# A change to a kernel

A Trainium2 kernel in raw Bass. Each change is traced through the code before it is run; then its result is given, and at the end why.

## The inputs

From the reference program:

~~~python
kernel_name = 'mk_flamingo_gated_d1_seqx_r8_9073a9'
~~~

The reference program's inputs, by name, type and shape:

~~~text
x: float32 [32, 64, 512]
ctx_4096: float32 [32, 64, 512]
g_xattn: float32 [1]
g_ffn: float32 [1]
L0_xattn_Wq: float32 [4096, 512]
L0_xattn_Wk: float32 [1024, 512]
L0_xattn_Wv: float32 [1024, 512]
L0_xattn_Wd: float32 [512, 4096]
L0_ffn_gate_w: float32 [1792, 512]
L0_ffn_gate_su: float32 [1792, 4]
L0_ffn_gate_sv: float32 [4, 512]
L0_ffn_up_w: float32 [1792, 512]
L0_ffn_up_su: float32 [1792, 4]
L0_ffn_up_sv: float32 [4, 512]
L0_ffn_down_w: float32 [512, 1792]
L0_ffn_down_su: float32 [512, 4]
L0_ffn_down_sv: float32 [4, 1792]
~~~

## The kernel

This version passes the check below. Parts that the changes do not touch are left out, as marked.

~~~python
from contextlib import ExitStack
import concourse.bass as bass
from concourse import mybir
F32 = mybir.dt.float32
F32R = mybir.dt.float32r
ALU = mybir.AluOpType
ACT = mybir.ActivationFunctionType
AX = mybir.AxisListType
P = 128
B, S, D = 32, 64, 512
T = B * S
TT = T // P
KC = D // P
HKV, G, DK = 8, 4, 128
C = 256
NCH = T // C
CB = C // S
CT = C // P
NU = HKV * NCH
HS = S // 2
NR = 2 * G
LR = S + HS
I = 1792
NJ = I // P
NP = 3 * NJ
R = 4
NTB = D // HS
SCALE = float(DK) ** -0.5
MASKED = -3.0e38
EPS = 1e-5
NB = 2
BT = T // (2 * NB)
NHP = HKV * G // 2
NV, NK = NCH, HKV // 2
Q0 = NV + NK
NQ = Q0 + NB * NHP
NW = NQ - NV
NF = NB * NJ
def bass_flamingo_gated_block(nc, x, ctx_t, g_xattn, g_ffn, w1, wq, wd, wf, sf_l, sf_r, out):
    with ExitStack() as es:
        flamingo(nc, es, x, ctx_t, g_xattn, g_ffn, w1, wq, wd, wf, sf_l, sf_r, out)
def flamingo(nc, es, x, ctx_t, g_xattn, g_ffn, w1, wq, wd, wf, sf_l, sf_r, out):
    base = 16512
    def at(kib, name, shape, dt=F32):
        return nc.alloc_sbuf_tensor_at(name, shape, dt, offset=base + int(kib * 1024))
    def sem(name):
        return es.enter_context(nc.semaphore(name))
    def f32(ap):
        return ap.bitcast(F32)
    def f32r(ap):
        return ap.bitcast(F32R)
    kd = nc.dram_tensor("k_scratch", [HKV, NCH, P, C], F32).ap()
    vd = nc.dram_tensor("v_scratch", [HKV, NCH, P, CT, DK], F32).ap()
    qd = nc.dram_tensor("q_scratch", [HKV, NCH, P, 2, CB, 2, S], F32).ap()
    ed = nc.dram_tensor("ffn_eff_scratch", [NP, P, D], F32).ap()
    td = nc.dram_tensor("x2_scratch", [TT // 2, 2, NTB, HS, NTB // 4, HS], F32).ap()
# ... lines 57 to 109 left out
    X = at(23, "X", [P, TT, D])
# ... lines 111 to 139 left out
    banks = es.enter_context(nc.psum_tensor("bank", [P, 8, 512], F32))
# ... lines 141 to 186 left out
    LOADS = [0, 1, 2, 3, *range(1, NCH)]
    E_GAP = (NV - 1, NV)
    E_AT = {q: m for m, q in enumerate(q for q in range(NQ) if q not in E_GAP)}
    E_MOVE = E_AT[NV + 1]
    STATS = {q: m for m, q in enumerate((0, 3, 5, 7, 11, 15, 19, 23))}
    APPLY, COLUMNS, X_SPLIT = ({q + n: m for q, m in STATS.items()} for n in range(1, 4))
    WD_FIRST = range(NQ - 8, NQ - 4)
    WV_ORDER = (0, 4, 3, 2, 1, 5, 6)
    def c_load(j):
        return j + 3 if j else 0
    def c_buffer(i):
        return c_raw[i % 2] if i else c_first
    def by_block(ap):
        return ap.rearrange("p k (b h s) -> p k h b s", h=2, s=HS)
    def rows_of(ap):
        return ap.rearrange("p k (b s) -> p k b s", s=HS)
    V_BUFFER = (0, 1, 0, 1, 0, 0, 0, 0)
    def v_stored(q):
        return V_BUFFER[:q].count(V_BUFFER[q])
    def wq_pair(w):
        n = (w - NK) % NHP
        return n // 2, n % 2
    def w_buffer(w):
        return w if w < 2 else 2 + w % 2
    def block_of(q):
        return (q - Q0) // NHP
    def result(q, e, half):
        if q < NV:
            return v_st[V_BUFFER[q]][:, 4 * e:4 * e + 4, half, :]
        if q < Q0:
            return kq[q % 2][:, e, :, half * P:(half + 1) * P]
        return q_st[q % 2][:, :, 2 * half:2 * half + 2, e, :]
    def split(q, ap):
        if q < Q0:
            return ap.rearrange("p (n c) -> p n c", n=4)
        return ap.rearrange("p (n c s) -> p n c s", n=4, c=2)
    NWD = NU // 4
    def second(u):
        return u % (NU // 2) // 4, 4 * (u // (NU // 2)) + u % 4
    def o_buffer(u):
        return 2 if u == 1 else u % 2
    def last_unit(m):
        return NU // 2 * (m // 4) + NU // 2 - 4 + m % 4
    NPAIR = NU // 2
    def output_bank(i):
        if i >= 2 * NU - 4:
            return 4 + i - (2 * NU - 4)
        if i == 2 * NU - 5:
            return 2
        if i < 2:
            return 1 - i
        return 6 if i % 4 == 1 else (3 * (i // 4) + i % 4 + (i % 4 == 0)) % 2 ^ 1
    def output_before(i):
        n = 3 * (i // 4) + (0, 0, 1, 2)[i % 4] - 2
        return 4 * (n // 3) + (0, 2, 3)[n % 3]
    def score_bank(u):
        return 5 if u in (1, 3) else u - 2 if u in (4, 5) else 6 + u % 2
    def prob_of(p):
        return prob[p % 2 if p >= 2 else 2 + p]
    def pt_of(p):
        return pt[p % 2 if p >= 2 else 2 + p]
    def key_block(u, half, b):
        at = b * S + half * HS if second(u)[1] < NCH // 2 else half * P + b * HS
        return k_sb[u % 2][:, at:at + HS]
    def value_bank(u):
        return 4 if u < 2 or u >= NU - 2 else 2
    def value_columns(u):
        return slice(u % 2 * G * S, (u % 2 + 1) * G * S)
    WD_LATE = {2 * k: (k, (0, 1)) for k in range(2, NWD)}
    WD_EARLY = {2 * k + 1: (k, (0, 1, 2, 3) if k == 1 else (2, 3)) for k in range(1, NWD)}
# ... lines 257 to 260 left out
    F_FIRST = NPAIR - 2
    def d_buffer(n):
        return 0 if n % 2 == 0 else 1 if n < 13 else 2
    def down_bank(n, k):
        return 4 + k % 4 if n < NF - 1 else (0, 1, 3, 4, 2, 5, 6, 7)[k]
    def ffn_tile(n, k):
        return 2 * (4 * (n // NJ) + k % 4) + k // 4
    block = es.enter_context(nc.Block())
    @block.sync
    def _(sp):
        def load_c(i):
            if 3 <= i < 6:
                sp.wait_ge(a_chi, i - 1)
                sp.wait_ge(c_split, i - 2)
            if i >= 6:
                sp.wait_ge(g_cl, 3 * (i - 4))
            sp.dma_start(c_buffer(i)[:, :, :], ctx_t[LOADS[i]]).then_inc(d_c[i % 2], 16)
        def store_k(c):
            for n in range(4):
                sp.wait_ge(a_k, 4 * c + n + 1)
                sp.dma_start(kd[:, c].rearrange("h p t -> p h t")[:, 2 * n:2 * n + 2, :],
                             k_st[:, 2 * n:2 * n + 2, :]).then_inc(d_ko[n], 16)
        def load_w1(part):
            i, j = W1_PARTS[part]
            to = wk_raw[:, i:j, :] if i < HKV else wv_raw[:, i - HKV:j - HKV, :]
            sp.dma_start(to, w1[i:j].rearrange("n p d -> p n d")).then_inc(d_w1[part], 16)
        def load_x(m):
            if m:
                sp.wait_ge(p_xt, 2 * m)
            sp.dma_start(x_st[:, :, :], x[2 * m:2 * m + 2].rearrange("n p d -> p n d")).then_inc(d_x, 16)
        def load_w(w):
            if w < 2:
                sp.wait_ge(v_wvl, 7)
                sp.wait_ge(d_vo[1], 16 * 2)
            elif w < 4:
                sp.wait_ge(p_p[3], NV)
            else:
                sp.wait_ge(g_wa, 3 * (w - 1))
            if w < NK:
                raw = w1[2 * w:2 * w + 2].rearrange("e p d -> p e d")
            else:
                g, ep = wq_pair(w)
                raw = wq[g][:, ep * 2 * D:(ep + 1) * 2 * D].rearrange("p (e d) -> p e d", e=2)
            sp.dma_start(w_raw[w_buffer(w)][:, :, :], raw).then_inc(d_wq[w % 2], 16)
        def load_lr(m):
            if m:
                sp.wait_ge(v_lr, 2 * m)
            if m == E_MOVE:
                sp.wait_ge(v_e, m)
            sp.dma_start(el_raw[m >= E_MOVE][:, :], sf_l[m]).then_inc(d_lr, 16)
            sp.dma_start(er_raw[m >= E_MOVE][:, :], sf_r[m]).then_inc(d_lr, 16)
        def load_e(m):
            if m:
                sp.wait_ge(v_e, m)
            if m == E_MOVE:
                sp.wait_ge(p_p[3], NV)
            sp.dma_start(e_raw[m >= E_MOVE][:, :], wf[m]).then_inc(d_e, 16)
        def store_e(m):
            sp.wait_ge(v_e, m + 1)
            sp.dma_start(ed[m], e_eff[:, :]).then_inc(d_eo, 16)
        def store_q(q):
            sp.wait_ge(a_c11, q + 1)
            sp.wait_ge(v_c22, q + 1)
            sp.wait_ge(v_c21, q + 1)
            sp.wait_ge(v_c12, q + 1)
            if q < NV:
                sp.dma_start(vd[:, q].rearrange("h p t d -> p h (t d)"),
                             v_st[V_BUFFER[q]][:, :, :, :].rearrange("p h t d -> p h (t d)")).then_inc(d_vo[V_BUFFER[q]], 16)
                return
            w = q - NV
            if w < NK:
                for e in range(2):
                    sp.dma_start(kd[2 * w + e, NCH // 2:].rearrange("a p t -> p a t"),
                                 kq[q % 2][:, e, :, :]).then_inc(d_kq[w % 2], 16)
                return
            b, (g, ep) = block_of(q), wq_pair(w)
            sp.dma_start(qd[g, 4 * b:4 * b + 4, :, ep].rearrange("a p c e s -> p a (c e s)"),
                         q_st[q % 2][:, :, :, :, :].rearrange("p a c e s -> p a (c e s)")).then_inc(d_qo[w % 2], 16)
        def load_wd(k):
            if k:
                sp.wait_ge(g_wd, 4 * k)
            sp.dma_start(wd_raw[:, :, :], wd[k % HKV].rearrange("p (e d) -> p e d", e=G)).then_inc(d_wd, 16)
        def load_X(n):
            sp.dma_start(X[:, 4 * n:4 * n + 4, :], x[4 * n:4 * n + 4].rearrange("n p d -> p n d")).then_inc(d_X, 16)
        def load_q_k(u):
            g, c = second(u)
            last = (c // 4) * NHP + 2 * g + 1
            if u >= 2:
                sp.wait_ge(p_st, u - 1)
            for n in (last - 1, last):
                sp.wait_ge(d_qo[n % 2], 16 * (n // 2 + 1))
            sp.dma_start(q_sb[u % 2][:, :, :, :, :].rearrange("p a c e s -> p (a c e s)"),
                         qd[g, c].rearrange("p a c e s -> p (a c e s)")).then_inc(d_q[u % 2], 16)
            sp.dma_start(k_sb[u % 2][:, :], kd[g, c]).then_inc(d_k[u % 2], 16)
        def load_v(u):
            g, c = second(u)
            if u >= 2:
                sp.wait_ge(p_o, u - 1)
            sp.dma_start(v_sb[u % 2][:, :, :], vd[g, c]).then_inc(d_v[u % 2], 16)
        sp.dma_start(c_first[:, :2, :], ctx_t[0][:, :2, :]).then_inc(d_c0, 16)
        load_w1(0)
        sp.dma_start(c_first[:, 2:, :], ctx_t[0][:, 2:, :]).then_inc(d_c1, 16)
        for part in range(1, 5):
            load_w1(part)
        load_c(1)
        for part in range(5, len(W1_PARTS)):
            load_w1(part)
        load_c(2)
        sp.dma_start(graw[:, 0:1], g_xattn[None, :].to_broadcast([P, 1])).then_inc(d_g, 16)
        sp.dma_start(graw[:, 1:2], g_ffn[None, :].to_broadcast([P, 1])).then_inc(d_g, 16)
        load_c(3)
        store_k(0)
        load_x(0)
        load_lr(0)
        load_e(0)
        load_c(4)
        store_k(1)
        load_c(5)
        store_k(2)
        store_k(3)
        def quad_dmas(q):
            w = q - NV
            m = E_AT[q] if q in E_AT else 0
            if q:
                store_q(q - 1)
            if m:
                store_e(m - 1)
                load_e(m)
            if q + 6 < len(LOADS):
                load_c(q + 6)
            if q in E_AT and m + 1 < NP:
                load_lr(m + 1)
            if q in (NV - 4, NV - 3):
                load_w(q - NV + 4)
            if w == 0:
                load_w(2)
            if 0 <= w and w + 3 < NW:
                load_w(w + 3)
            if q in COLUMNS and COLUMNS[q] < 7:
                load_x(COLUMNS[q] + 1)
        for q in range(NQ):
            if q == NQ - 2:
                load_q_k(2)
                load_q_k(3)
            quad_dmas(q)
            if q == NQ - 3:
                load_wd(1)
            if q == NQ - 1:
                load_q_k(4)
                load_q_k(5)
                store_q(q)
                store_e(NP - 1)
                load_v(2)
                load_v(3)
                load_q_k(6)
                load_q_k(7)
            if q == Q0 + NHP:
                sp.wait_ge(p_p[3], Q0 + NHP)
                load_wd(0)
            if q in range(Q0 + NHP + 1, Q0 + NHP + 3):
                load_X(q - Q0 - NHP - 1)
            if q == Q0 + NHP + 8:
                sp.wait_ge(v_xlo, 8)
                for n in range(4):
                    sp.wait_ge(d_ko[n], 16 * NCH // 2)
                sp.wait_ge(d_vo[0], 16 * V_BUFFER.count(0))
                sp.wait_ge(d_vo[1], 16 * V_BUFFER.count(1))
                for n in range(2):
                    sp.wait_ge(d_kq[n], 16 * NK)
                for u in range(2):
                    load_q_k(u)
                    load_v(u)
        def turn_columns(m):
            t = xt2[m >= 4]
            sp.wait_ge(v_xt2, m + 1)
            for a in range(4):
                sp.dma_start(td[m, :, :, :, a, :].rearrange("p b i j -> i (p b) j"),
                             t[a * HS:(a + 1) * HS, :, :].rearrange("i p (b j) -> i (p b) j", j=HS)).then_inc(d_xt2, 16)
            sp.wait_ge(d_xt2, 64 * (m + 1))
            if m:
                sp.wait_ge(v_x2lo, m if m <= 4 else 2 * m - 4)
            for n, (p, half) in enumerate(((1, 0), (0, 0), (0, 1), (1, 1))):
                sp.dma_start(xb2[:, n, :, :],
                             td[m, p, 8 * half:8 * half + 8].rearrange("(k b) i a j -> (b i) k (a j)", b=4)).then_inc(d_xb2, 16)
        def load_f(n):
            j = n % NJ
            if n:
                sp.wait_ge(g_fw, 3 * n)
            sp.dma_start(f_raw[:, :, :], ed[3 * j:3 * j + 2].rearrange("n p d -> p n d")).then_inc(d_f, 16)
        def load_down(n):
            if n:
                sp.wait_ge(g_dn, n)
            sp.dma_start(dn_raw[:, :], ed[3 * (n % NJ) + 2]).then_inc(d_dn, 16)
        for p in range(3, NPAIR):
# ... lines 455 to 459 left out
            if p == 4:
# ... lines 461 to 463 left out
                load_X(3)
            if p % 2 == 1 and p // 2 + 1 < NWD:
                load_wd(p // 2 + 1)
            if p == NPAIR - 4:
                sp.wait_ge(d_eo, 16 * NP)
                for n in range(2):
                    sp.wait_ge(d_qo[n], 16 * NB * NHP // 2)
# ... lines 471 to 493 left out
    def _(pe):
        def three_pass(to, pairs, start=True, stop=True, onto=False):
            n = 0
            for (ah, al), (bh, bl) in pairs:
                for a, b in ((ah, bh), (ah, bl), (al, bh)):
                    last = pe.matmul(to, a, b, start=(start and n == 0), stop=(stop and n == 3 * len(pairs) - 1),
                                     skip_group_check=onto)
                    n += 1
            return last
        def keys(c):
# ... lines 504 to 507 left out
            for h in range(HKV):
                to = bank[h // 2][:, (h % 2) * C:(h % 2 + 1) * C]
                if c == 0:
                    pe.wait_ge(v_wk, h + 1)
                if h % 2 == 0 and c:
                    pe.wait_ge(a_k, 4 * c + h // 2 - 3)
                pairs = [((wk_hi[:, h, k, :], wk_lo[:, h, k, :]), (c_hi[p][:, k, :], c_lo[p][:, k, :]))
                         for k in range(KC)]
                if c == 0 and h == 0:
                    pe.wait_ge(v_c0, 1)
                    three_pass(to, pairs[:2], stop=False)
# ... lines 519 to 524 left out
        def columns(m):
            for p in range(2):
                pe.wait_ge(a_xn, 2 * m + p + 1)
                if m:
                    pe.wait_ge(a_xt, 2 * m + p - 1)
                for k in range(KC):
                    last = pe.transpose(f32r(bank[4 + p][:, k * P:(k + 1) * P]), x_cols[:, p, k * P:(k + 1) * P],
                                        ident_r[:, :])
                last.then_inc(p_xt, 1)
        def effective(m):
            pe.wait_ge(v_lr, 2 * (m + 1))
            pe.wait_ge(a_lr, 2 * (m + 1))
            if m:
                pe.wait_ge(v_e, m)
            pe.matmul(bank[7][:, :], el[:96, :], er[:96, :], start=True, stop=True).then_inc(p_e, 1)
# ... lines 540 to 542 left out
        def product(q, n, to, a, b, onto=False):
            w, s = q - NV, q % 4
            if q < NV:
                pairs = [((cc[:, s, 0, b, k, :], cc[:, s, 1, b, k, :]), (wv_hi[:, a, k, :], wv_lo[:, a, k, :]))
                         for k in range(2)]
                out = bank[to][:, :]
            else:
                right = cc if q < Q0 else xc[block_of(q)]
                pairs = [((wa_hi[w % 2][:, a, k, :], wa_lo[w % 2][:, a, k, :]),
                          (right[:, :, 0, b, k, :], right[:, :, 1, b, k, :])) for k in range(2)]
                out = bank[to][:, :].rearrange("p (s t) -> p s t", s=4)
            three_pass(out, pairs, start=not onto, onto=onto).then_inc(p_p[n], 1)
        def quad(q):
            if q == 0:
                pe.wait_ge(v_wvl, 7)
                pe.wait_ge(a_k, 4 * NCH // 2 - 3)
            else:
                pe.wait_ge(a_c11, q)
            if q < NV:
                pe.wait_ge(a_ch, 3 * (q + 1))
                pe.wait_ge(g_cl, 3 * (q + 1))
            else:
                pe.wait_ge(a_wa, 3 * (q - NV + 1))
                pe.wait_ge(g_wa, 3 * (q - NV + 1))
            if q >= Q0:
                pe.wait_ge(a_xhi, 4 * (block_of(q) + 1))
                pe.wait_ge(v_xlo, 4 * (block_of(q) + 1))
            product(q, 1, 0, 0, 0)
            if q:
                pe.wait_ge(v_t2, q)
            else:
                pe.wait_ge(a_k, 4 * NCH // 2 - 2)
            product(q, 6, 1, 4, 4)
            if q:
                pe.wait_ge(v_c12, q)
            else:
                pe.wait_ge(a_k, 4 * NCH // 2 - 1)
            product(q, 5, 2, 3, 3)
            if q in COLUMNS:
                columns(COLUMNS[q])
            if q:
                pe.wait_ge(v_c21, q)
            else:
                pe.wait_ge(a_k, 4 * NCH // 2)
            product(q, 4, 3, 2, 6)
            pe.wait_ge(a_s1, q + 1)
            product(q, 2, 0, 1, 1, onto=True)
            pe.wait_ge(v_t1, q + 1)
            product(q, 7, 1, 5, 5, onto=True)
            if q in E_AT:
                effective(E_AT[q])
            pe.wait_ge(a_s5, q + 1)
            product(q, 3, 2, 6, 2, onto=True)
        def scores(u):
# ... lines 597 to 608 left out
            if u >= 8:
                pe.wait_ge(v_turn, u - 1)
            if u >= 8 and u % 2 == 0:
                pe.wait_ge(v_y, 2 * u - 10)
            columns = bank[score_bank(u)][:, :G * LR].rearrange("p (a e s) -> p a e s", a=2, e=2)
# ... lines 614 to 620 left out
        def weighted_values(u):
            pe.wait_ge(v_pt, u // 2 + 1)
            pe.wait_ge(d_v[u % 2], 16 * (u // 2 + 1))
            if u == 0:
                pe.wait_ge(v_turn, 4)
                pe.wait_ge(v_e, NP)
            elif u == 2:
                pe.wait_ge(v_turn, 6)
            if u and u % 2 == 0:
                pe.wait_ge(v_o, 2 * u)
            if u == NU - 2:
# ... lines 632 to 634 left out
            for half in range(2):
                for b in range(CB):
                    rows = slice(b * HS, (b + 1) * HS)
                    to = bank[value_bank(u) + b][:, value_columns(u)].rearrange("p (e s) -> p e s", e=G)
                    last = pe.matmul(to[:, :, half * HS:], v_sb[u % 2][rows, half, :],
                                     turned[rows, :, S:] if half else turned[rows, :, :S],
                                     start=not half, stop=bool(half), skip_group_check=True)
            last.then_inc(p_o, 1)
        def output(i):
# ... lines 644 to 654 left out
            elif i < 4:
                pe.wait_ge(v_y, i - 1)
            elif i < 2 * NU - 5 and i % 4 == 1:
                pe.wait_ge(v_turn, min((i + 7) // 2, NU - 2) + 1)
            elif i < 2 * NU - 5:
# ... lines 660 to 695 left out
        def ffn_product(n, number, to, a, b, onto=False):
            blk = n // NJ
            lo = x2_lo_last[:, :, 0] if blk == 1 and b == 6 else x2_lo[blk][:, :, b]
            three_pass(bank[to][:, :].rearrange("p (s t) -> p s t", s=4),
                       [((wf_hi[:, a, k, :], wf_lo[:, a, k, :]), (x2_hi[blk][:, :, b, k, :], lo[:, :, k, :]))
                        for k in range(2)], start=not onto, onto=onto).then_inc(p_f[number], 1)
        def gate_up(n):
            if n % NJ == 0:
# ... lines 704 to 766 left out
    def _(a):
        def chi(c):
            a.wait_ge(d_c[c % 2], 16 * ((c + 1) // 2))
            if c >= 2:
                a.wait_ge(p_k, 4 * (c - 1))
            a.activation(c_hi[c % 2][:, :, :], c_buffer(c)[:, :, :], ACT.Copy).then_inc(a_chi, 1)
        def wv_hi_of(n):
            k = WV_ORDER[n]
            if k < 3:
                part = {0: 0, 1: 2, 2: 6}[k]
                a.wait_ge(d_w1[5 + part // 2], 16)
                raw = wv_raw[:, part:part + 2, :]
            else:
                a.wait_ge(v_ws, 4)
                raw = wvs[:, k - 3, :, :]
            a.activation(wv_hi[:, k, :, :], raw, ACT.Copy).then_inc(a_wvh, 1)
        def keys_out(c):
            for n in range(4):
                a.wait_ge(p_k, 4 * c + n + 1)
                if c:
                    a.wait_ge(d_ko[n], 16 * c)
                a.activation(k_st[:, 2 * n:2 * n + 2, :], bank[n][:, :].rearrange("p (h t) -> p h t", h=2),
                             ACT.Copy).then_inc(a_k, 1)
                if 1 <= c <= 2 and 4 * (c - 1) + n < 7:
                    wv_hi_of(4 * (c - 1) + n)
        def c_combinations(j):
            s, raw = j % 4, by_block(c_buffer(c_load(j))[:, :, :])
            if j == 0:
                a.wait_ge(d_c0, 16)
                a.wait_ge(d_c1, 16)
            else:
                a.wait_ge(d_c[c_load(j) % 2], 16 * ((c_load(j) + 1) // 2))
            a.wait_ge(g_ct, 4 * (j + 1))
            if 1 <= j <= 3:
                a.wait_ge(p_k, 4 * NCH // 2)
                if j == 3:
                    for n in range(4):
                        a.wait_ge(d_ko[n], 16 * NCH // 2)
            if j >= 4:
                a.wait_ge(p_p[3], j - 3)
            a.activation(rows_of(cc[:, s, 0, 0:2, :, :].rearrange("p n k t -> p (n k) t")), raw[:, :, 0],
                         ACT.Copy).then_inc(a_ch, 1)
            a.activation(rows_of(cc[:, s, 0, 2, :, :]), raw[:, 2:, 1], ACT.Copy).then_inc(a_ch, 1)
            a.activation(cc[:, s, 0, 3:7, :, :], ct[:, :, :, :], ACT.Copy).then_inc(a_ch, 1)
        def apply1(m):
            a.wait_ge(g_nm, m + 1)
            for p in range(2):
                a.activation(x_st[:, p, :], x_st[:, p, :], ACT.Identity, bias=shift[:, p:p + 1],
                             scale=rstd[:, p:p + 1]).then_inc(a_xn, 1)
        def x_columns(m):
            a.wait_ge(p_xt, 2 * m + 1)
            if m:
                a.wait_ge(v_xlo, m)
            a.activation(xb[:, 1:3, :, :], bank[4][:, :].rearrange("p (n k t) -> p n k t", n=2, k=2),
                         ACT.Copy).then_inc(a_xt, 1)
            a.wait_ge(p_xt, 2 * m + 2)
            a.activation(xb[:, 0:4:3, :, :], bank[5][:, :].rearrange("p (n k t) -> p n k t", n=2, k=2),
                         ACT.Copy).then_inc(a_xt, 1)
        def x_hi(m):
            a.wait_ge(g_t, 4 * (m + 1))
            if m < 2:
                a.wait_ge(v_wvl, 7)
                a.wait_ge(p_k, 4 * NCH // 2)
                a.wait_ge(g_cl, 3)
            else:
                a.wait_ge(p_p[3], NV if m < 4 else Q0)
            a.activation(xc[m // 4][:, m % 4, 0, :, :, :], xb[:, 1:8, :, :], ACT.Copy).then_inc(a_xhi, 1)
        def left_hi(w):
            p, raw, sums = w % 2, w_raw[w_buffer(w)], ws[w_buffer(w)]
            a.wait_ge(d_wq[p], 16 * (w // 2 + 1))
            if w == 0:
                a.wait_ge(g_cl, 3 * NCH)
            elif w == 1:
                a.wait_ge(p_p[3], NV)
            else:
                a.wait_ge(p_p[3], NV + w - 1)
            a.activation(wa_hi[p][:, 0:2, :, :].rearrange("p n k d -> p (n k d)"), raw[:, 0, :],
                         ACT.Copy).then_inc(a_wa, 1)
            a.activation(wa_hi[p][:, 2, :, :].rearrange("p k d -> p (k d)"), raw[:, 1, D // 2:],
                         ACT.Copy).then_inc(a_wa, 1)
            a.wait_ge(g_s, 4 * (w + 1))
            a.activation(wa_hi[p][:, 3:7, :, :], sums[:, :, :, :], ACT.Copy).then_inc(a_wa, 1)
        def lr_hi(m):
            a.wait_ge(d_lr, 32 * (m + 1))
            if m:
                a.wait_ge(p_e, m)
            a.activation(el[:, :], el_raw[m >= E_MOVE][:, :], ACT.Copy).then_inc(a_lr, 1)
            a.activation(er[:, :], er_raw[m >= E_MOVE][:, :], ACT.Copy).then_inc(a_lr, 1)
        def quad(q):
            w = q - NV
            if -1 <= w < NW - 1 and q < NQ - 1:
                left_hi(w + 1)
            a.wait_ge(p_p[1], q + 1)
            if q:
                a.wait_ge(v_t2, q)
            a.activation(s1[:, :], bank[0][:, :], ACT.Copy).then_inc(a_s1, 1)
            if q == 0:
                lr_hi(0)
            a.wait_ge(p_p[5], q + 1)
            if q:
                a.wait_ge(v_c22, q)
            a.activation(s5[:, :], bank[2][:, :], ACT.Copy).then_inc(a_s5, 1)
            if q in X_SPLIT:
                x_hi(X_SPLIT[q])
            if q in COLUMNS:
                x_columns(COLUMNS[q])
            a.wait_ge(p_p[2], q + 1)
            if 2 <= q < NV:
                a.wait_ge(d_vo[V_BUFFER[q]], 16 * v_stored(q))
            if q == NV:
                a.wait_ge(d_vo[0], 16 * V_BUFFER.count(0))
            if 2 <= w < NK + 2:
                a.wait_ge(d_kq[w % 2], 32 * (w // 2))
            if w >= NK + 2:
                a.wait_ge(d_qo[w % 2], 16 * ((w - NK) // 2))
            a.activation(result(q, 0, 0), split(q, bank[0][:, :]), ACT.Copy).then_inc(a_c11, 1)
            if q + 2 < NCH:
                c_combinations(q + 2)
            if q + 1 in E_AT:
                lr_hi(E_AT[q + 1])
            if q in APPLY:
                apply1(APPLY[q])
            if q == NQ - 2:
                exponentials(0)
        def output_hi(k, e):
            if e == 0:
                a.wait_ge(d_wd, 16 * (k + 1))
                if k >= 2:
                    a.wait_ge(p_y, 8 * (k - 1))
                if k == 1:
                    a.wait_ge(p_p[3], NQ)
                    a.wait_ge(v_e, NP)
            a.activation(wd_hi[k % 2][:, e, :], wd_raw[:, e, :], ACT.Copy).then_inc(a_wd, 1)
        def exponentials(p):
            a.wait_ge(g_sub, 2 * p + 2)
            a.activation(prob_of(p)[:, :, :], prob_of(p)[:, :, :], ACT.Exp, scale=SCALE).then_inc(a_exp, 1)
        def out_hi(u):
            a.wait_ge(p_o, u // 2 * 2 + 2)
            if u % 2:
                a.wait_ge(v_o, 2 * u)
            if u >= 2:
                a.wait_ge(p_y, 2 * u - 2)
            for n in range(2):
                a.activation(o_hi[u % 2][:, :, n * P:(n + 1) * P].rearrange("p e (b s) -> p b e s", b=2),
                             banks[:, value_bank(u) + 2 * n:value_bank(u) + 2 * n + 2, value_columns(u)].rearrange(
                                 "p b (e s) -> p b e s", e=G), ACT.Copy).then_inc(a_o, 1)
        def apply2(m):
            a.wait_ge(g_nm, 8 + m + 1)
            if m:
                a.wait_ge(v_xt2, m)
            for p in range(2):
                a.activation(xn2[:, p, :], X[:, 2 * m + p, :], ACT.Identity, bias=shift[:, p:p + 1],
                             scale=rstd[:, p:p + 1]).then_inc(a_xn2, 1)
        def x2_hi_of(m):
            blk, s = m // 4, m % 4
            if m < 4:
                a.wait_ge(g_t2, 4 * (m + 1))
            else:
                a.wait_ge(v_x2s, 4 * (m - 3))
            if m == 4:
                a.wait_ge(p_y, 2 * NU)
            if m == 7:
                a.wait_ge(p_yf, 8 * 12)
            a.activation(x2_hi[blk][:, s].rearrange("p n k t -> p (n k) t"),
                         xb2[:, 1:8, :, :].rearrange("p n k t -> p (n k) t"), ACT.Copy).then_inc(a_x2hi, 1)
        def gate_up_hi(n, part):
            if part == 0:
                a.wait_ge(d_f, 16 * (n + 1))
                if n:
                    a.wait_ge(p_f[2], n)
                a.activation(wf_hi[:, 0:2, :, :].rearrange("p n k d -> p (n k d)"), f_raw[:, 0, :],
                             ACT.Copy).then_inc(a_fw, 1)
            if part == 1:
                if n:
                    a.wait_ge(p_f[4], n)
                a.activation(wf_hi[:, 2, :, :].rearrange("p k d -> p (k d)"), f_raw[:, 1, D // 2:],
# ... lines 943 to 948 left out
        def down_hi(n):
            a.wait_ge(d_dn, 16 * (n + 1))
            if 0 < n < NF - 1:
                a.wait_ge(p_yf, 8 * n)
            a.activation(dn_hi[n == NF - 1][:, :], dn_raw[:, :], ACT.Copy).then_inc(a_dn, 1)
        def d_hi_of(n, half):
            a.wait_ge(v_m, 2 * n + half + 1)
            if n >= 2:
                a.wait_ge(p_yf, 8 * (n - 1))
            if n == 13:
                a.wait_ge(v_x2lo, 12)
            a.activation(d_hi[d_buffer(n)][:, half, :], bank[2 * half][:, :], ACT.Copy).then_inc(a_d, 1)
        def scaled(k):
            n = NF - 2
            a.wait_ge(p_yf, 8 * n + k + 1)
            if k == 5:
                a.wait_ge(v_m, 2 * NF - 1)
            elif k == 6:
                a.wait_ge(v_f12, NF)
            else:
                a.wait_ge(g_c22, NF)
                a.wait_ge(v_f21, NF)
            a.activation((f1, ft1, ft2)[k - 5][:, :], bank[down_bank(n, k)][:, :], ACT.Copy,
                         scale=tg[:, 1:2]).then_inc(a_yf, 1)
# ... lines 973 to 1057 left out
    def _(v):
        def c0_lo(half):
            part = slice(2 * half, 2 * half + 2)
            v.wait_ge(a_chi if half else a_c0, 1)
            v.tensor_tensor(c_lo[0][:, part, :], c_first[:, part, :], f32(c_hi[0][:, part, :]),
                            ALU.subtract).then_inc(v_c1 if half else v_c0, 1)
        def wv_sums():
            for part in range(5, 9):
                v.wait_ge(d_w1[part], 16)
            v.wait_ge(a_w1, HKV)
            v.wait_ge(v_wk, HKV)
            a11, a12, a21, a22 = (wv_raw[:, 2 * n:2 * n + 2, :] for n in range(4))
            v.tensor_tensor(wvs[:, 0], a21, a22, ALU.add).then_inc(v_ws, 1)
            v.tensor_tensor(wvs[:, 2], a11, a21, ALU.subtract).then_inc(v_ws, 1)
            v.wait_ge(v_ws, 1)
            v.tensor_tensor(wvs[:, 1], wvs[:, 0], a11, ALU.subtract).then_inc(v_ws, 1)
            v.wait_ge(v_ws, 3)
            v.tensor_tensor(wvs[:, 3], a12, wvs[:, 1], ALU.subtract).then_inc(v_ws, 1)
        def wv_lo_of(n):
            k = WV_ORDER[n]
            raw = wv_raw[:, {0: 0, 1: 2, 2: 6}[k]:{0: 2, 1: 4, 2: 8}[k], :] if k < 3 else wvs[:, k - 3, :, :]
            v.wait_ge(a_wvh, n + 1)
            v.wait_ge(v_ws, 4)
            v.tensor_tensor(wv_lo[:, k, :, :], raw, f32(wv_hi[:, k, :, :]), ALU.subtract).then_inc(v_wvl, 1)
        def ln_bn(rows):
            for p in range(2):
                v.bn_stats(bn[:, p, :], rows(p)).then_inc(v_bn, 1)
        def ln_moments(n):
            v.wait_ge(v_bn, 2 * n + 2)
            if 1 <= n <= 12:
                v.wait_ge(g_nm, n)
            for p in range(2):
                v.bn_aggr(moments[:, p, :], bn[:, p, :]).then_inc(v_ln, 1)
            v.wait_ge(v_ln, 2 * n + 2)
            v.tensor_scalar(veps[:, :], moments[:, :, 1], EPS, None, ALU.add).then_inc(v_eps, 1)
            if n < 12:
                v.tensor_scalar(neg_mean[:, :], moments[:, :, 0], -1.0, None, ALU.mult).then_inc(v_nm, 1)
        def stats1(m):
            v.wait_ge(d_x, 16 * (m + 1))
            ln_bn(lambda p: x_st[:, p, :])
        def x_lo(m):
            v.wait_ge(a_xhi, m + 1)
            to = xc[m // 4][:, m % 4]
            v.tensor_tensor(to[:, 1], xb[:, 1:8, :, :], f32(to[:, 0]), ALU.subtract).then_inc(v_xlo, 1)
        def lr_lo(m):
            v.wait_ge(a_lr, 2 * (m + 1))
            n = m >= E_MOVE
            for to, raw, part in ((el, el_raw[n], slice(64, 96)), (er, er_raw[n], slice(32, 64))):
                v.tensor_tensor(to[part, :], raw[part, :], f32(to[part, :]), ALU.subtract).then_inc(v_lr, 1)
        def effective(m):
            v.wait_ge(p_e, m + 1)
            v.wait_ge(d_e, 16 * (m + 1))
            if m:
                v.wait_ge(d_eo, 16 * m)
            v.tensor_tensor(e_eff[:, :], bank[7][:, :], e_raw[m >= E_MOVE][:, :], ALU.mult).then_inc(v_e, 1)
        def quad(q):
            w = q - NV
            if q:
                v.wait_ge(v_c12, q)
            v.wait_ge(p_p[6], q + 1)
            v.wait_ge(a_s1, q + 1)
            v.tensor_tensor(t1[:, :], bank[1][:, :], s1[:, :], ALU.add).then_inc(v_t1, 1)
            if q == 0:
                lr_lo(0)
            if q in APPLY:
                if q - 1 not in X_SPLIT:
                    stats1(APPLY[q])
                ln_moments(APPLY[q])
            if q - 1 in X_SPLIT:
                x_lo(X_SPLIT[q - 1])
            if q == NQ - 2:
                maxima(0)
            if q == NQ - 1:
                inverse(0)
                maxima(1)
                probs_turned(0)
            v.wait_ge(p_p[7], q + 1)
            if q:
                v.wait_ge(v_c21, q)
            v.tensor_tensor(t2[:, :], bank[1][:, :], s1[:, :], ALU.add).then_inc(v_t2, 1)
            if q >= NQ - 2:
                effective(E_AT[q])
            v.wait_ge(v_t2, q + 1)
            v.wait_ge(a_s5, q + 1)
            if 2 <= q < NV:
                v.wait_ge(d_vo[V_BUFFER[q]], 16 * v_stored(q))
            if q == NV:
                v.wait_ge(d_vo[0], 16 * V_BUFFER.count(0))
            if 2 <= w < NK + 2:
                v.wait_ge(d_kq[w % 2], 32 * (w // 2))
            if w >= NK + 2:
                v.wait_ge(d_qo[w % 2], 16 * ((w - NK) // 2))
            v.tensor_tensor(result(q, 1, 1), split(q, t2[:, :]), split(q, s5[:, :]), ALU.add).then_inc(v_c22, 1)
            v.wait_ge(p_p[4], q + 1)
            v.tensor_tensor(result(q, 1, 0), split(q, t2[:, :]), split(q, bank[3][:, :]),
                            ALU.subtract).then_inc(v_c21, 1)
            v.wait_ge(p_p[3], q + 1)
            v.tensor_tensor(result(q, 0, 1), split(q, bank[2][:, :]), split(q, t1[:, :]), ALU.add).then_inc(v_c12, 1)
            if q in E_AT and q < NQ - 2:
                effective(E_AT[q])
            if q + 1 in E_AT:
                lr_lo(E_AT[q + 1])
            if q in STATS and q in X_SPLIT:
                stats1(STATS[q])
            if q == NQ - 2:
                sums(0)
        def turned(u):
            v.wait_ge(p_st, u + 1)
            v.transpose(prob_of(u // 2)[:, u % 2 * G:(u % 2 + 1) * G, :].rearrange("p n k -> p (n k)"),
                        bank[score_bank(u)][:, :G * LR]).then_inc(v_turn, 1)
        def maxima(p):
            v.wait_ge(g_mask, p + 1)
            if p:
                v.wait_ge(g_sub, 2 * p)
            for n, keys in enumerate((slice(0, HS), slice(HS, LR))):
                v.tensor_reduce(row_max[:, :, n], prob_of(p)[:, :, keys], AX.X, ALU.max).then_inc(v_max, 1)
        def sums(p):
            v.wait_ge(a_exp, p + 1)
            for n, keys in enumerate((slice(0, HS), slice(HS, LR))):
                v.tensor_reduce(row_sum[:, :, n], prob_of(p)[:, :, keys], AX.X, ALU.add).then_inc(v_sum, 1)
        def inverse(p):
            v.wait_ge(v_sum, 2 * p + 2)
            if p:
                v.wait_ge(g_p, 2 * p)
            v.reciprocal(row_inv[:, :, :], row_sum[:, :, :]).then_inc(v_inv, 1)
        def probs_turned(p):
            v.wait_ge(g_p, 2 * p + 2)
            if p == 2:
                v.wait_ge(g_wa, 3 * NW)
            if p >= 4:
                v.wait_ge(p_o, 2 * p - 2)
            v.transpose(pt_of(p)[:, :, :].rearrange("p n k -> p (n k)"),
                        prob_of(p)[:, :, :].rearrange("p n k -> p (n k)")).then_inc(v_pt, 1)
        def out_lo(u):
            if u >= 2:
                v.wait_ge(p_y, 2 * u - 2)
            if u == 3:
                v.wait_ge(d_eo, 16 * NP)
            for n in range(2):
                v.wait_ge(a_o, 2 * u + n + 1)
                lo, hi = (o[:, :, n * P:(n + 1) * P].rearrange("p e (b s) -> p b e s", b=2)
                          for o in (o_lo[o_buffer(u)], o_hi[u % 2]))
                v.tensor_tensor(lo, banks[:, value_bank(u) + 2 * n:value_bank(u) + 2 * n + 2, value_columns(u)].rearrange(
                    "p b (e s) -> p b e s", e=G), f32(hi), ALU.subtract).then_inc(v_o, 1)
        def add_to_x(i):
            u, t = i // 2, i % 2
            v.wait_ge(p_y, i + 1)
            if i == 0:
                v.wait_ge(d_X, 32)
            if i == NU:
                v.wait_ge(d_X, 64)
            to = X[:, CT * second(u)[1] + t, :]
            v.scalar_tensor_tensor(to, bank[output_bank(i)][:, :], tg[:, 0:1], to, ALU.mult, ALU.add).then_inc(v_y, 1)
        def stats2(m):
            v.wait_ge(v_y, 2 * last_unit(m) + 2)
            if m:
                if m <= 4:
                    v.wait_ge(a_xn2, 2 * m)
                else:
                    v.wait_ge(g_xn, 2 * (m - 4))
            ln_bn(lambda p: X[:, 2 * m + p, :])
        def turned2(m):
            if m < 4:
                v.wait_ge(a_xn2, 2 * m + 2)
            else:
                v.wait_ge(g_xn, 2 * (m - 4) + 2)
            if m:
                v.wait_ge(d_xt2, 64 * m)
            v.transpose(xt2[m >= 4][:, :, :].rearrange("p n d -> p (n d)"),
                        xn2[:, :, :].rearrange("p n d -> p (n d)")).then_inc(v_xt2, 1)
        def x2_sums(m):
            n = 4 * (m - 4)
            v.wait_ge(d_xb2, 64 * (m + 1))
            v.tensor_tensor(xb2[:, 4], xb2[:, 0], xb2[:, 1], ALU.subtract).then_inc(v_x2s, 1)
            v.tensor_tensor(xb2[:, 6], xb2[:, 3], xb2[:, 0], ALU.subtract).then_inc(v_x2s, 1)
            v.wait_ge(v_x2s, n + 1)
            v.tensor_tensor(xb2[:, 5], xb2[:, 3], xb2[:, 4], ALU.subtract).then_inc(v_x2s, 1)
            v.wait_ge(v_x2s, n + 3)
            v.tensor_tensor(xb2[:, 7], xb2[:, 5], xb2[:, 2], ALU.subtract).then_inc(v_x2s, 1)
        def x2_lo_of(m, last=False):
            blk, s = m // 4, m % 4
            v.wait_ge(a_x2hi, m + 1)
            for to, part in ([(x2_lo[0], slice(0, 7))] if blk == 0 else
                             [(x2_lo_last, slice(6, 7))] if last else [(x2_lo[1], slice(0, 6))]):
                v.tensor_tensor(to[:, s].rearrange("p n k t -> p (n k) t"),
                                xb2[:, 1 + part.start:1 + part.stop, :, :].rearrange("p n k t -> p (n k) t"),
                                f32(x2_hi[blk][:, s, part]).rearrange("p n k t -> p (n k) t"),
                                ALU.subtract).then_inc(v_x2lo, 1)
        def ffn_sums(n):
            v.wait_ge(p_f[6], n + 1)
            v.wait_ge(a_f1, n + 1)
            if n:
                v.wait_ge(v_f12, n)
            v.tensor_tensor(ft1[:, :], bank[1][:, :], f1[:, :], ALU.add).then_inc(v_f1, 1)
# ... lines 1252 to 1265 left out
        def d_lo_of(n, half):
            v.wait_ge(a_d, 2 * n + half + 1)
            if n >= 2:
                v.wait_ge(p_yf, 8 * (n - 1))
            v.tensor_tensor(d_lo[d_buffer(n)][:, half, :], bank[2 * half][:, :], f32(d_hi[d_buffer(n)][:, half, :]),
                            ALU.subtract).then_inc(v_d, 1)
        def gated_second(n):
            v.wait_ge(a_silu, 2 * n + 2)
            v.wait_ge(g_c22, n + 1)
            v.tensor_tensor(bank[2][:, :], bank[2][:, :], f5[:, :], ALU.mult).then_inc(v_m, 1)
        def add_ffn(n, tiles):
            for k in tiles:
                v.wait_ge(p_yf, 8 * n + k + 1)
                if n == NF - 1 and k >= 5:
                    v.wait_ge(g_yf, k - 4)
                to = X[:, ffn_tile(n, k), :]
                v.scalar_tensor_tensor(to, bank[down_bank(n, k)][:, :], tg[:, 1:2], to, ALU.mult, ALU.add).then_inc(v_yf, 1)
# ... lines 1283 to 1349 left out
        for n in range(NF):
# ... lines 1351 to 1376 left out
            if n in SUMS2:
                x2_lo_of(SUMS2[n])
            if n in ROWS2 and n not in SUMS2:
                stats2(ROWS2[n])
        add_ffn(NF - 1, range(8))
    @block.gpsimd
    def _(g):
# ... lines 1384 to 1391 left out
        def c_lo_of(c):
            g.wait_ge(a_chi, c + 1)
            if c >= 2:
                g.wait_ge(p_k, 4 * (c - 1))
            g.tensor_tensor(c_lo[c % 2][:, :, :], c_buffer(c)[:, :, :], f32(c_hi[c % 2][:, :, :]),
                            ALU.subtract).then_inc(c_split, 1)
# ... lines 1398 to 1413 left out
        def c_combinations_lo(j):
            to, raw = cc[:, j % 4], by_block(c_buffer(c_load(j))[:, :, :])
            g.wait_ge(a_ch, 3 * j + 1)
            g.tensor_tensor(rows_of(to[:, 1, 0:2].rearrange("p n k t -> p (n k) t")), raw[:, :, 0],
                            rows_of(f32(to[:, 0, 0:2]).rearrange("p n k t -> p (n k) t")),
                            ALU.subtract).then_inc(g_cl, 1)
            g.wait_ge(a_ch, 3 * j + 2)
            g.tensor_tensor(rows_of(to[:, 1, 2]), raw[:, 2:, 1], rows_of(f32(to[:, 0, 2])),
                            ALU.subtract).then_inc(g_cl, 1)
            g.wait_ge(a_ch, 3 * j + 3)
            g.tensor_tensor(to[:, 1, 3:7], ct[:, :, :, :], f32(to[:, 0, 3:7]), ALU.subtract).then_inc(g_cl, 1)
        def ln_pow(n):
            g.wait_ge(v_eps, n + 1)
            if 1 <= n <= 8:
                g.wait_ge(a_xn, 2 * n)
            elif 8 < n <= 12:
                g.wait_ge(a_xn2, 2 * (n - 8))
            g.tensor_tensor(rstd[:, :], veps[:, :], neg_half[:, :], ALU.pow).then_inc(g_pow, 1)
            if n < 12:
                g.wait_ge(g_pow, n + 1)
                g.wait_ge(v_nm, n + 1)
                g.tensor_tensor(shift[:, :], neg_mean[:, :], rstd[:, :], ALU.mult).then_inc(g_nm, 1)
        def x_sums(m):
            g.wait_ge(a_xt, 2 * m + 2)
            g.tensor_tensor(xb[:, 4], xb[:, 0], xb[:, 1], ALU.subtract).then_inc(g_t, 1)
            g.tensor_tensor(xb[:, 6], xb[:, 3], xb[:, 0], ALU.subtract).then_inc(g_t, 1)
            g.wait_ge(g_t, 4 * m + 1)
            g.tensor_tensor(xb[:, 5], xb[:, 3], xb[:, 4], ALU.subtract).then_inc(g_t, 1)
            g.wait_ge(g_t, 4 * m + 3)
            g.tensor_tensor(xb[:, 7], xb[:, 5], xb[:, 2], ALU.subtract).then_inc(g_t, 1)
        def left_sums(w):
# ... lines 1445 to 1448 left out
            if w == 1:
                g.wait_ge(v_lr, 2 * E_MOVE)
            if w == 2:
                g.wait_ge(p_p[3], NV)
# ... lines 1453 to 1461 left out
        def left_lo(w):
            p, raw, sums = w % 2, w_raw[w_buffer(w)], ws[w_buffer(w)]
            raws = (raw[:, 0, :], raw[:, 1, D // 2:], sums[:, :, :, :].rearrange("p n k d -> p (n k d)"))
            for n, (part, raw) in enumerate(zip((slice(0, 2), slice(2, 3), slice(3, 7)), raws)):
                g.wait_ge(a_wa, 3 * w + n + 1)
                g.tensor_tensor(wa_lo[p][:, part, :, :].rearrange("p n k d -> p (n k d)"), raw,
                                f32(wa_hi[p][:, part, :, :]).rearrange("p n k d -> p (n k d)"),
                                ALU.subtract).then_inc(g_wa, 1)
        def output_lo(h, e):
            g.wait_ge(a_wd, 4 * h + e + 1)
            g.tensor_tensor(wd_lo[h % 2][:, e, :], wd_raw[:, e, :], f32(wd_hi[h % 2][:, e, :]),
                            ALU.subtract).then_inc(g_wd, 1)
        def masked(p):
            if p == 0:
                g.wait_ge(v_const, 4)
            g.wait_ge(v_turn, 2 * p + 2)
            to = prob_of(p)[:, :, :].rearrange("p n (j k) -> p n j k", j=3)[:, :, 0:3:2, :]
            g.tensor_tensor(to, to, mask[:, :].rearrange("p (o j k) -> p o j k", o=1, j=1).broadcast_to([P, NR, 2, HS]),
                            ALU.add).then_inc(g_mask, 1)
        def less_max(p):
            g.wait_ge(v_max, 2 * p + 2)
            for n, keys in enumerate((slice(0, HS), slice(HS, LR))):
                to = prob_of(p)[:, :, keys]
                g.tensor_tensor(to, to, row_max[:, :, n:n + 1].broadcast_to([P, NR, keys.stop - keys.start]),
                                ALU.subtract).then_inc(g_sub, 1)
        def over_sum(p):
            g.wait_ge(v_inv, p + 1)
            for n, keys in enumerate((slice(0, HS), slice(HS, LR))):
                to = prob_of(p)[:, :, keys]
                g.tensor_tensor(to, to, row_inv[:, :, n:n + 1].broadcast_to([P, NR, keys.stop - keys.start]),
                                ALU.mult).then_inc(g_p, 1)
        def apply2(m):
            g.wait_ge(g_pow, 8 + m + 1)
            if m:
                g.wait_ge(v_xt2, m)
            for p in range(2):
                g.tensor_scalar(xn2[:, p, :], X[:, 2 * m + p, :], moments[:, p, 0:1], rstd[:, p:p + 1], ALU.subtract,
                                ALU.mult).then_inc(g_xn, 1)
        def x2_sums(m):
            g.wait_ge(d_xb2, 64 * (m + 1))
            g.tensor_tensor(xb2[:, 4], xb2[:, 0], xb2[:, 1], ALU.subtract).then_inc(g_t2, 1)
            g.tensor_tensor(xb2[:, 6], xb2[:, 3], xb2[:, 0], ALU.subtract).then_inc(g_t2, 1)
            g.wait_ge(g_t2, 4 * m + 1)
            g.tensor_tensor(xb2[:, 5], xb2[:, 3], xb2[:, 4], ALU.subtract).then_inc(g_t2, 1)
            g.wait_ge(g_t2, 4 * m + 3)
            g.tensor_tensor(xb2[:, 7], xb2[:, 5], xb2[:, 2], ALU.subtract).then_inc(g_t2, 1)
# ... lines 1508 to 1521 left out
        def ffn_left_lo(n, part):
            g.wait_ge(a_fw, 3 * n + part + 1)
            cols, raw = ((slice(0, 2), f_raw[:, 0, :]), (slice(2, 3), f_raw[:, 1, D // 2:]),
                         (slice(3, 7), fs[:, :, :, :].rearrange("p n k d -> p (n k d)")))[part]
            g.tensor_tensor(wf_lo[:, cols, :, :].rearrange("p n k d -> p (n k d)"), raw,
                            f32(wf_hi[:, cols, :, :]).rearrange("p n k d -> p (n k d)"),
                            ALU.subtract).then_inc(g_fw, 1)
        def down_lo(n):
            g.wait_ge(a_dn, n + 1)
            g.tensor_tensor(dn_lo[n == NF - 1][:, :], dn_raw[:, :], f32(dn_hi[n == NF - 1][:, :]),
                            ALU.subtract).then_inc(g_dn, 1)
        def second_up(n):
            g.wait_ge(v_f2, n + 1)
            g.wait_ge(a_f5, n + 1)
            g.tensor_tensor(f5[:, :], ft2[:, :], f5[:, :], ALU.add).then_inc(g_c22, 1)
# ... lines 1537 to 1554 left out
        def add_scaled(k):
            to = X[:, ffn_tile(NF - 2, k), :]
            g.wait_ge(a_yf, k - 4)
            g.tensor_tensor(to, to, (f1, ft1, ft2)[k - 5][:, :], ALU.add).then_inc(g_yf, 1)
# ... lines 1559 to 1565 left out
        for q in range(NQ):
# ... lines 1567 to 1570 left out
            if q + 2 < NCH:
                c_sums(q + 2)
            if q < NV and q in APPLY:
                ln_pow(APPLY[q])
            if q + 2 < NCH:
                c_combinations_lo(q + 2)
            if 0 <= w + 1 < NW:
                left_lo(w + 1)
            if q == NV and q in APPLY:
                ln_pow(APPLY[q])
            if 0 <= w + 2 < NW:
                left_sums(w + 2)
            if q > NV and q in APPLY:
                ln_pow(APPLY[q])
            if q in COLUMNS:
                x_sums(COLUMNS[q])
            if q in WD_FIRST:
                output_lo(0, q - WD_FIRST[0])
# ... lines 1589 to 1623 left out
def kernel(**inputs):
# ... lines 1625 to 1635 left out
    down = a["L0_ffn_down_w"].T.reshape(NJ, P, D)
    wf = np.stack([*up, down], 1).reshape(NP, P, D)
    su, sv = ({n: a[f"L0_ffn_{n}_{x}"] for n in ("gate", "up", "down")} for x in ("su", "sv"))
    left, right = np.zeros((NJ, 3, 4, 32, P), np.float32), np.zeros((NJ, 3, 4, 32, KC, P), np.float32)
# ... lines 1640 to 1647 left out
    arrays = {
        "x": a["x"].reshape(TT, P, D), "ctx_t": ctx, "g_xattn": a["g_xattn"], "g_ffn": a["g_ffn"],
        "w1": np.concatenate([wk, wv]), "wq": wq, "wd": wd, "wf": wf,
        "sf_l": left.reshape(NP, P, P), "sf_r": right.reshape(NP, P, D),
    }
    arrays = {k: np.ascontiguousarray(v) for k, v in arrays.items()}
    nc = bacc.Bacc("TRN2", target_bir_lowering=False, num_devices=1)
    args = [nc.dram_tensor(f"in_{k}", v.shape, F32, kind="ExternalInput").ap() for k, v in arrays.items()]
    out = nc.dram_tensor("out", [TT, P, D], F32, kind="ExternalOutput").ap()
# ... lines 1657 to 1660 left out
~~~

## The check

Each version is built for the chip and then run in the instruction-level simulator with its race detector on. The run must end, and the outputs must be finite and agree with the reference within bounds. A version can fail by a data race, a semaphore race, a deadlock, NaN or inf, wrong values, a read of memory that it has not written, or a refusal by the build. The simulator fills memory that was never written with NaN and refuses most reads of bytes that still belong to an earlier tile.

## Change 1, to the kernel above

~~~diff
--- before.py
+++ after.py
@@ -383,12 +383,14 @@
             m = E_AT[q] if q in E_AT else 0
             if q:
                 store_q(q - 1)
+            if q in E_AT and m + 1 < NP and m + 1 != E_MOVE:
+                load_lr(m + 1)
             if m:
                 store_e(m - 1)
                 load_e(m)
             if q + 6 < len(LOADS):
                 load_c(q + 6)
-            if q in E_AT and m + 1 < NP:
+            if q in E_AT and m + 1 == E_MOVE:
                 load_lr(m + 1)
             if q in (NV - 4, NV - 3):
                 load_w(q - NV + 4)
@@ -854,12 +856,16 @@
             a.activation(er[:, :], er_raw[m >= E_MOVE][:, :], ACT.Copy).then_inc(a_lr, 1)
         def quad(q):
             w = q - NV
-            if -1 <= w < NW - 1 and q < NQ - 1:
+            copy_first = q in COLUMNS and w >= 0
+            copied_first = copy_first and q - 1 in X_SPLIT
+            if -1 <= w < NW - 1 and q < NQ - 1 and not copy_first:
                 left_hi(w + 1)
             a.wait_ge(p_p[1], q + 1)
             if q:
                 a.wait_ge(v_t2, q)
             a.activation(s1[:, :], bank[0][:, :], ACT.Copy).then_inc(a_s1, 1)
+            if copy_first:
+                left_hi(w + 1)
             if q == 0:
                 lr_hi(0)
             a.wait_ge(p_p[5], q + 1)
@@ -868,7 +874,7 @@
             a.activation(s5[:, :], bank[2][:, :], ACT.Copy).then_inc(a_s5, 1)
             if q in X_SPLIT:
                 x_hi(X_SPLIT[q])
-            if q in COLUMNS:
+            if q in COLUMNS and not copied_first:
                 x_columns(COLUMNS[q])
             a.wait_ge(p_p[2], q + 1)
             if 2 <= q < NV:
@@ -880,6 +886,8 @@
             if w >= NK + 2:
                 a.wait_ge(d_qo[w % 2], 16 * ((w - NK) // 2))
             a.activation(result(q, 0, 0), split(q, bank[0][:, :]), ACT.Copy).then_inc(a_c11, 1)
+            if copied_first:
+                x_columns(COLUMNS[q])
             if q + 2 < NCH:
                 c_combinations(q + 2)
             if q + 1 in E_AT:
@@ -1120,8 +1128,7 @@
             if q == 0:
                 lr_lo(0)
             if q in APPLY:
-                if q - 1 not in X_SPLIT:
-                    stats1(APPLY[q])
+                stats1(APPLY[q])
                 ln_moments(APPLY[q])
             if q - 1 in X_SPLIT:
                 x_lo(X_SPLIT[q - 1])
@@ -1157,8 +1164,6 @@
                 effective(E_AT[q])
             if q + 1 in E_AT:
                 lr_lo(E_AT[q + 1])
-            if q in STATS and q in X_SPLIT:
-                stats1(STATS[q])
             if q == NQ - 2:
                 sums(0)
         def turned(u):
~~~

### Trace

1. Hunks in diff order.
 - Sync `quad_dmas`: `load_lr(m + 1)` moves ahead of `store_e(m - 1)`, `load_e(m)` and `load_c(q + 6)`, except when `m + 1 == E_MOVE`. It touches `el_raw`, `er_raw`, `d_lr`, `v_lr`.
 - ACT `quad`: `left_hi(w + 1)` moves behind the `s1` copy when `copy_first`. It touches `wa_hi`, `a_wa`, bank 0, `a_s1`.
 - ACT `quad`: `x_columns` is skipped at its old place when `copied_first`, and runs after the `a_c11` copy. It touches banks 4 and 5, `xb`, `a_xt`.
 - DVE `quad`: `stats1(APPLY[q])` becomes unconditional, and the `stats1(STATS[q])` at the quad's end is removed. It touches `x_st`, `bn`, `v_bn`.

2. Constants. NV=8, NK=4, Q0=12, NHP=16, NQ=44, NW=36, NP=42. `E_AT` maps q 0..6 to 0..6 and q 9..43 to 7..41, so E_MOVE=7. STATS keys are 0,3,5,7,11,15,19,23. APPLY: 1,4,6,8,12,16,20,24. COLUMNS: 2,5,7,9,13,17,21,25. X_SPLIT: 3,6,8,10,14,18,22,26.
 - `copy_first` holds at q = 9,13,17,21,25. `copied_first` also needs q-1 in X_SPLIT: only q=9 (8 is there; 12,16,20,24 are not).
 - The stats change: q in APPLY with q-1 in X_SPLIT is only q=4, and q in both STATS and X_SPLIT is only q=3. So exactly `stats1(1)` moves, from the end of quad 3 into quad 4, and each m still runs once.

3. Is each `load_lr` still issued once? Old: q in E_AT with m+1<42. New: the two conditions split on m+1==7. q=6 (m=6) takes the late place, q=0..5 and 9..42 the early one. At q=7,8, `q in E_AT` is false. At q=43, m+1=42 fails. Loads 1..41 appear once each and in order.

4. Can the earlier `load_lr(m+1)` deadlock sync? It waits `v_lr >= 2*(m+1)`, which is `lr_lo(m)`, at the end of DVE quad q-1 (quad 0 for m=0).
 - q=0: `load_lr(1)` waits `v_lr` 2. `lr_lo(0)` follows t1 of quad 0 and needs `a_lr` 2 from `lr_hi(0)`, which needs `d_lr` 32 from the prelude. `load_c(6)` is now behind this wait, but it feeds `c_combinations(3)`, which ACT runs in quad 1. Nothing before `lr_lo(0)` wants it.
 - q=1: `load_lr(2)` waits `v_lr` 4, `lr_lo(1)` at the end of quad 0. `lr_hi(1)` comes after `c_combinations(2)`, whose data is `load_c(5)`, in the prelude. `effective(0)` needs `load_e(0)`, also in the prelude.
 - q=2: `lr_lo(2)` follows `effective(1)`, which needs `d_e` 32 and `d_eo` 16: `load_e(1)` and `store_e(0)`, both issued in `quad_dmas(1)`. `c_combinations(3)` needs `load_c(6)`, issued at q=0.
 - General: `lr_lo(m)` needs `load_lr(m)`, `load_e(m-1)` and `store_e(m-2)`, all from the preceding turn of `quad_dmas`. `c_combinations(q+1)` needs `load_c(q+4)`, from turn q-2.
 - q=6: `load_lr(7)` also waits `v_e` 7, i.e. `effective(6)`, which needs `load_e(6)`. The late place keeps `load_e(6)` ahead of it. An early place would have closed a cycle; the exclusion avoids that.
 - q=9: `load_lr(8)` waits `v_lr` 16, `lr_lo(7)` at the end of quad 8, fed by `load_lr(7)` at q=6. No `load_e(7)` is needed for it.
 - q=42: `load_lr(41)` waits `v_lr` 82, `lr_lo(40)` at the end of quad 41. `effective(39)` is ahead of it and its loads are from turn 41. `effective(40)` sits mid-quad 42 and is not needed.
 No cycle.

5. Does the early load overwrite raw rows still being read? `lr_hi(m)` reads both raws, and `lr_lo(m)` waits `a_lr 2*(m+1)` and reads them before `v_lr` reaches 2(m+1). Both readers are thus behind the wait. `el_raw[1]` at q=9 is the buffer `load_lr(7)` already filled behind `v_e` 7, so its former contents are gone. On `d_lr`, the wait for 32(m+1) was met before the next pair of DMAs issues, since `v_lr` follows from `a_lr`; the Trainium skill's DMA page warns that two DMAs in flight on one semaphore can fill each other's count, but here the two share one total of 32 and both must finish.

6. `left_hi(w+1)` behind s1. Could PE need it to produce p_p[1] at q+1? PE quad q waits `a_wa >= 3*(q-NV+1)`. At q=9 that is 6, met by `left_hi(0)` and `left_hi(1)` in quads 7 and 8; `left_hi(2)` is needed only at quad 10 (9). At q=25 it is 54, w=17, with `left_hi(17)` run in quad 24. `v_t2 >= q` is from the previous quad. So s1 never depends on the delayed copy.

7. Do sync and Pool cope? Sync's `load_w(w+3)` waits `g_wa 3*(w+2)`, i.e. `left_lo(w+1)`, which waits the delayed `a_wa`. At q=9: `load_w(4)` waits 9, `left_lo(2)`, `left_hi(2)`, s1(9), PE quad 9. PE quad 9 wants `a_c11` 9, whose copy in quad 8 waits for no store still unissued (`d_vo[0]` stores are at or before turn 8). In the later cases the `d_qo` wait at q-1 covers store q-3, issued at turn q-2. `left_hi(w+1)` needs `load_w(w+1)` from turn q-2, and `g_s 4*(w+2)` from `left_sums(w+1)` in Pool quad q-1. That closes without a cycle.

8. Overwrites of `wa_hi[p]`: `left_hi(2)` waits `p_p[3]` 9, the last product of quad 8, which used buffer 0 (w=0). The wait moved with the call. The next Pool `left_sums(w+2)` writes the other parity than `left_hi(w+1)` reads (ws[3] against ws[2] at q=9). Some lines of `left_sums` are left out, but `left_lo(w+1)` stands ahead of it on Pool and waits all three `a_wa` increments.

9. `x_columns(3)` after `a_c11` at q=9. PE `columns(3)` waits `a_xn` 8 (`apply1(3)`, ACT quad 8) and `a_xt` 5 and 6 (`x_columns(2)`, quad 7); neither is the moved one. The copy waits `p_xt` 7 and 8 and `v_xlo` 3, from `x_lo(2)` in DVE quad 9, fed by `x_hi(2)` in ACT quad 8. Its output feeds Pool `x_sums(3)`, behind `left_lo(2)`, so PE quad 10's `g_wa` 9 does not hang on it. `x_hi(3)` in quad 10 waits `g_t` 16.

10. Bank conflicts from it? ACT reads banks 4 and 5 later. The next printed PE writer there is `columns(4)` at q=13, behind `a_xt` 7 and 8. Products use banks 0..3, `effective` bank 7. Sync's `load_x(4)` waits `p_xt` 8, unrelated to the copy's time.

11. `stats1(1)` in quad 4. `load_x(1)` issues at turn 2 after `p_xt` 2, so `d_x` 32 arrives. `bn` was last read by `ln_moments(0)`, closed by `v.wait_ge(v_ln, 2*n+2)`. `ln_moments(1)` waits `v_bn` 4, so the close neighbour on DVE is fenced. `apply1(1)` overwrites `x_st` only after `g_nm` 2, which follows `v_eps` 2. Pool's `ln_pow(1)` waits in quad 4 for DVE after t1(4); PE quad 4 needs `g_cl` 15, from Pool quad 2. The removed block carried only the `d_x` wait, and the same wait is in the new call. `x_lo(0)` comes after it, as before, and still waits `a_xhi` 1; `x_columns(1)` at q=5 waits `v_xlo` 1.

12. Weighing. Every moved call keeps its own waits, each runs once, and values are unchanged. New names are plain Python booleans. The riskiest access is the early `load_lr(m+1)` into `el_raw`/`er_raw`, closed by `sp.wait_ge(v_lr, 2 * m)`; the E_MOVE exclusion avoids the cycle at q=6. The forecast is that the version passes.

Verdict before the run: it passes the check (chance of passing: 94 in 100).

### Result

The version passed the check. It also gave the right result on a Trainium2 chip.

## Why change 1 passed

A near version deadlocked:

~~~text
DeadlockException: Deadlock detected!
simulate(): machine quiescent with 37 timeline(s) still parked — deadlock:
  core 0 I-10627: parked on SemWait { wait: SyncWait { sync_type: semaphore, id: 122, ant_name: Some("d_vo0"), wait_mode: sem_ge_imm, wait_value: Some(80), wait_reg: None }, receive_overhead_ns: 8 }
  core 0 I-12840: parked on SemWait { wait: SyncWait { sync_type: semaphore, id: 130, ant_name: Some("d_e"), wait_mode: sem_ge_imm, wait_value: Some(112), wait_reg: None }, receive_overhead_ns: 11 }
[cut]
~~~

From that version to this one:

~~~diff
--- before.py
+++ after.py
@@ -384,5 +384,5 @@
             if q:
                 store_q(q - 1)
-            if q in E_AT and m + 1 < NP:
+            if q in E_AT and m + 1 < NP and m + 1 != E_MOVE:
                 load_lr(m + 1)
             if m:
@@ -391,4 +391,6 @@
             if q + 6 < len(LOADS):
                 load_c(q + 6)
+            if q in E_AT and m + 1 == E_MOVE:
+                load_lr(m + 1)
             if q in (NV - 4, NV - 3):
                 load_w(q - NV + 4)
@@ -856,4 +858,5 @@
             w = q - NV
             copy_first = q in COLUMNS and w >= 0
+            copied_first = copy_first and q - 1 in X_SPLIT
             if -1 <= w < NW - 1 and q < NQ - 1 and not copy_first:
                 left_hi(w + 1)
@@ -872,5 +875,5 @@
             if q in X_SPLIT:
                 x_hi(X_SPLIT[q])
-            if q in COLUMNS and q - 1 not in X_SPLIT:
+            if q in COLUMNS and not copied_first:
                 x_columns(COLUMNS[q])
             a.wait_ge(p_p[2], q + 1)
@@ -884,5 +887,5 @@
                 a.wait_ge(d_qo[w % 2], 16 * ((w - NK) // 2))
             a.activation(result(q, 0, 0), split(q, bank[0][:, :]), ACT.Copy).then_inc(a_c11, 1)
-            if q in COLUMNS and q - 1 in X_SPLIT:
+            if copied_first:
                 x_columns(COLUMNS[q])
             if q + 2 < NCH:
~~~

The easiest place to break is `load_lr(7)`, at q = 6, where m = 6 and `m + 1 == E_MOVE`. Besides `v_lr` 14, it waits `sp.wait_ge(v_e, m)`, that is `v_e` 7. Only `effective(6)` at the end of Vector quad 6 gives that. `effective(6)` waits `v.wait_ge(d_e, 16 * (m + 1))`, 112, which needs `load_e(6)`, issued by the same sync queue in the same turn. The line `if q in E_AT and m + 1 == E_MOVE:` keeps this load behind `load_e(m)`, and `m + 1 != E_MOVE` keeps it out of the early place.

The near version lacked both. Sync would park on `v_e` 7 before issuing `load_e(6)`. The message shows the Vector side: I-12840 on `d_e` 112. I-10627 on `d_vo0` 80 is likely the Scalar wait of quad 7: `v_stored(7)` is 5, and the fifth store of buffer 0 is `store_q(6)`, issued in turn 7, which sync never reaches. The printed part does not show the sync wait.

The deciding rule comes from the code: one in-order issuing stream must not wait for work that needs a DMA it issues later. The other early loads wait only on `v_lr`, whose loads and stores were issued a turn earlier or before. The `x_columns` edits of the near diff change q = 7 only and are not needed for the cycle.

The trace in hindsight. The forecast was right. Step 4 decided it: it ran q = 6, found that `load_lr(7)` also waits `v_e` 7 and needs `load_e(6)` ahead, and said an early place would close a cycle, which the near version's message bears out. Step 7 has two slips that change nothing in the verdict. At q = 13 the result-buffer wait of quad 12 (w = 4) is on `d_kq`, not `d_qo`, though it still covers the store of q - 3. At q = 9, `load_w(2)` is issued in turn 8 by `if w == 0:`, not in turn q - 2, and is still ahead of `load_w(4)`. Step 8 partly rested on the left-out lines of `left_sums`. The pass settles for the simulator the doubts about the delayed `left_hi`, the late `x_columns(3)` at q = 9 and the moved `stats1(1)`; the chip run gave the right result too.

To carry over. When a DMA issue with waits is moved ahead of others on one queue, list every wait it can take, those of special indices such as `m == E_MOVE` included, and check that none depends on a DMA that the queue now issues later.
